# A change to a kernel

A Trainium2 kernel in raw Bass. Each change is traced through the code before it is run; then its result is given, and at the end why.

## The inputs

From the reference program:

~~~python
kernel_name = 'mk_xattn_seq_d2_seqx_r8_12c2cf'
~~~

The reference program's inputs, by name, type and shape:

~~~text
x: float32 [8, 256, 256]
ctx_2048: float32 [8, 64, 256]
mask_BxS2_ik0: int32 [8, 64]
L0_xattn_ln1_scale: float32 [256]
L0_xattn_ln1_offset: float32 [256]
L0_xattn_wq1: float32 [256, 2048]
L0_xattn_bq1: float32 [2048]
L0_xattn_wk1: float32 [256, 2048]
L0_xattn_bk1: float32 [2048]
L0_xattn_wv1: float32 [256, 2048]
L0_xattn_bv1: float32 [2048]
L0_xattn_wo1: float32 [2048, 256]
L0_xattn_bo1: float32 [256]
L0_xattn_bias_k1: float32 [1, 1, 16, 128]
L0_xattn_bias_v1: float32 [1, 1, 16, 128]
L0_xattn_ln2_scale: float32 [256]
L0_xattn_ln2_offset: float32 [256]
L0_xattn_wq2: float32 [256, 2048]
L0_xattn_bq2: float32 [2048]
L0_xattn_wk2: float32 [256, 2048]
L0_xattn_bk2: float32 [2048]
L0_xattn_wv2: float32 [256, 2048]
L0_xattn_bv2: float32 [2048]
L0_xattn_wo2: float32 [2048, 256]
L0_xattn_bo2: float32 [256]
L0_xattn_bias_k2: float32 [1, 1, 16, 128]
L0_xattn_bias_v2: float32 [1, 1, 16, 128]
L0_xattn_ln_mlp_scale: float32 [256]
L0_xattn_ln_mlp_offset: float32 [256]
L0_xattn_w_fc1: float32 [256, 1024]
L0_xattn_b_fc1: float32 [1024]
L0_xattn_w_fc2: float32 [1024, 256]
L0_xattn_b_fc2: float32 [256]
L1_xattn_q_w: float32 [256, 256]
L1_xattn_q_b: float32 [256]
L1_xattn_kv_w: float32 [256, 512]
L1_xattn_kv_b: float32 [512]
L1_xattn_out_w: float32 [256, 256]
L1_xattn_out_b: float32 [256]
L1_xattn_postnorm_w: float32 [256]
L1_xattn_mlp_w1: float32 [256, 1024]
L1_xattn_mlp_b1: float32 [1024]
L1_xattn_mlp_w2: float32 [1024, 256]
L1_xattn_mlp_b2: float32 [256]
~~~

## The kernel

This version passes the check below. Parts that the changes do not touch are left out, as marked.

~~~python
from contextlib import ExitStack
import concourse.bass as bass
from concourse import mybir
F32 = mybir.dt.float32
BF16 = mybir.dt.bfloat16
I32 = mybir.dt.int32
ALU = mybir.AluOpType
ACT = mybir.ActivationFunctionType
AX = mybir.AxisListType
P = 128
B, Q, T, D = 8, 256, 64, 256
H, K = 16, 128
DC = D // P
QT = Q // P
NU = B * QT
BT = B * T
T1 = T + 1
HT = H * T1
NG = 4
GC = HT // NG
F = 4 * D
FC = F // P
H1, DH = 16, 16
N1 = Q + T
LAYERS = 2
NPAIR = H // 2
# ... lines 27 to 30 left out
ROW_MASK = len(PRODUCTS) * DH
ROWS_1 = ROW_MASK + 1
ROWS_2 = ROW_MASK + 2
def build_program(nc, a, out):
    with ExitStack() as ctx:
        def sb(name, shape, dt=F32, c=ctx):
            return c.enter_context(nc.sbuf_tensor(name, shape, dt))
        sems = {}
        def sem(name):
# ... lines 40 to 46 stand in the diff
        mhalf = sb("mhalf", [P, 1])
        eps = sb("eps", [P, 2])
        tick = sb("tick", [P, 1])
# ... lines 50 to 53 left out
        z_sb = sb("z_sb", [P, 2, D])
        lnsc = sb("lnsc", [P, 4, 2, DC])
        b1c = sb("b1c", [P, 2, FC])
# ... lines 57 to 61 left out
        bkc = sb("bkc", [P, LAYERS, H], c=regA)
        bvc = sb("bvc", [P, LAYERS, H], c=regA)
# ... lines 64 to 68 left out
        kT = sb("kT", [P, 2, BT], c=regA)
        vT = sb("vT", [P, 2, BT], c=regA)
# ... lines 71 to 78 left out
        p_sb = sb("p_sb", [P, HT], c=regA)
        pn = sb("pn", [P, HT], c=regA)
        mx = sb("mx", [P, 2, H], c=regA)
# ... lines 82 to 84 left out
        pT = sb("pT", [P, NPAIR, P], c=regA)
# ... lines 86 to 88 left out
        y_sb = sb("y_sb", [P, NU, D], c=regB)
        hM = sb("hM", [P, 2, DC, 512], c=regB)
        gT = sb("gT", [P, 2, FC, 512], c=regB)
# ... lines 92 to 96 left out
        qbc = sb("qbc", [P, DC], c=regB)
        kbc = sb("kbc", [P, DC], c=regB)
        vbb = sb("vbb", [P, D], c=regB)
        obb = sb("obb", [P, D], c=regB)
# ... lines 101 to 104 left out
        latT = sb("latT", [P, DC, Q], c=regB)
        ctxd = sb("ctxd", [P, DC, 2, T], c=regB)
        proj = sb("proj", [P, 2, DC, N1], c=regB)
        part = sb("part", [P, 2, DC, 3, N1], BF16, c=regB)
        Qst = sb("Qst", [ROWS_2, 2, H1, Q], BF16, c=regB)
        Kst = sb("Kst", [ROWS_2, 2, H1, N1], BF16, c=regB)
        vlat = sb("vlat", [P, 2, 2, H1, 2, DH], c=regB)
        vctx = sb("vctx", [P, 2, H1, 2, DH], c=regB)
        mx1 = sb("mx1", [P, 2, QT, H1], c=regB)
        nmx = sb("nmx", [H1, 2, Q], BF16, c=regB)
        plat = gT[:].rearrange("p s (a i) n -> p s a i n", i=4)[:, 0]
        pctx = sb("pctx", [P, 2, 2, Q], c=regB)
        ssum = sb("ssum", [P, Q], c=regB)
        rsum = sb("rsum", [P, Q], c=regB)
        aT = sb("aT", [P, 4, Q], c=regB)
# ... lines 120 to 124 left out
        def wk_h(i, c):
            return wstage[:, i, c * K:(c + 1) * K]
        def wqT_h(i, m):
            return wstage[:, i, 256 + m * P:256 + (m + 1) * P]
        def wv_h(i, c):
            return wstage[:, i, 512 + c * K:512 + (c + 1) * K]
# ... lines 131 to 148 left out
        def wait(eng, s, value):
            if isinstance(value, int) and value <= 0:
                return
            eng.wait_ge(sem(s), value)
        @block.sync
        def _(sp):
            sp.dma_start(ctxT[:], a["ctxT"].rearrange("(c p) n -> p c n", p=P)).then_inc(sem("ctx_in"), 16)
# ... lines 156 to 163 left out
            def known(value):
                return value if isinstance(value, int) else sp.snap(sp.to_reg(value))
# ... lines 166 to 194 left out
            for layer in range(LAYERS):
                wait(sp, "av_mm", NU * layer)
                sp.dma_start(VWb[H:H + 1, :], a["bo"][layer:layer + 1, :]).then_inc(sem("bo_in"), 16)
                if layer == 0:
                    load_heads(0, 0)
                    small_loads()
                    sp.dma_start(x_sb[:], x_dram).then_inc(sem("x_in"), 16)
# ... lines 202 to 208 left out
            for n in range(2):
# ... lines 210 to 213 left out
                w1, w2 = mlpw[n]
                sp.dma_start(w1, a[f"w1_{n}"].rearrange("(c p) f -> p c f", p=P)).then_inc(sem(f"mlpw_in{n}"), 16)
# ... lines 216 to 224 left out
            for i in range(4):
                loads.append((ow[32 * i:32 * i + DH, :, :],
                              a["ow"].rearrange("(g i d) n -> i d g n", i=4, d=DH)[i]))
            for dst, src in loads:
                sp.dma_start(dst, src).then_inc(sem("l1w_in"), 16)
            L1_LOADS = 16 * len(loads)
# ... lines 231 to 247 stand in the diff
                for j, (jq, jk) in enumerate(PRODUCTS):
                    rows = slice(j * DH, (j + 1) * DH)
                    sp.dma_start(Qst[rows, s, :, :], qparts[s].rearrange("(h d) j q -> d h j q", d=DH)[:, :, jq, :]
                                 ).then_inc(sem(f"stack_in{s}"), 16)
                    sp.dma_start(Kst[rows, s, :, :], kparts[s].rearrange("(h d) j q -> d h j q", d=DH)[:, :, jk, :]
# ... lines 253 to 269 stand in the diff
            sp.wait_ge(sem("out_done"), 64)
        @block.gpsimd
        def _(pool):
            nc.gpsimd.memset(ident[:], 0.0).then_inc(sem("ident_zero"), 1)
# ... lines 274 to 302 left out
            def ctx_copy(b):
                wait(pool, "v_mm", b)
                for r in range(2):
                    last = nc.gpsimd.tensor_copy(ctxd[:, :, r, :], ctxT[:, :, bass.ds(b * T, T)])
                last.then_inc(sem("ctxd_done"), 1)
# ... lines 308 to 314 left out
        def _(pe):
            def mm(o, w, r, start=True, stop=True):
                return pe.matmul(o, w, r, start=start, stop=stop)
            pe.wait_ge(sem("ctx_in"), 16)
            pe.wait_ge(sem("ident_done"), 1)
            def kv_pair(layer, j):
                n = NPAIR * layer + j
                for i in range(2):
                    g = 2 * n + i
# ... lines 324 to 334 stand in the diff
                        mm(bank[4][:, m:m + 1], wqT_h(i, m), biaskc[:, layer, bass.ds(j * 2 + i, 1)])
                    for m in range(DC):
                        ins = mm(bank[4][:, 2 + m:3 + m], wo_h(i, m * P, (m + 1) * P), biasvc[:, layer, bass.ds(j * 2 + i, 1)])
                    ins.then_inc(sem("misc_mm"), 1)
# ... lines 339 to 345 stand in the diff
                    wait(pe, "vw_done", 4 * n + (1 if q == 3 else 0))
                    for e in range(2):
                        b = 2 * q + e
                        for i in range(2):
                            ins = mm(bank[(5, 6, 7, 5)[q]][64 * i:64 * i + 64, e * D:(e + 1) * D],
                                     vT[:, i, b * T:(b + 1) * T], wo_h(i))
# ... lines 352 to 372 left out
            def att_unit(layer, k2, s, qt, first=False, last=False):
# ... lines 374 to 376 left out
                wait(pe, "sub_done", n - 1)
# ... lines 378 to 402 left out
            def pv(layer, b, qt):
# ... lines 404 to 408 left out
                mm(bank[7][:, 0:D], pTb[0:H + 1, :], VWb[:], False, True).then_inc(sem("av_mm"), 1)
            pe.wait_ge(sem("small_in"), 16 * 9)
            for layer in range(LAYERS):
                if layer:
                    pe.wait_ge(sem("sub_done"), NU * layer)
# ... lines 414 to 423 left out
                pe.wait_ge(sem("vT_done"), H * (layer + 1))
                pe.wait_ge(sem("wk_done"), H * (layer + 1))
# ... lines 426 to 442 left out
            def mlp(n):
                w1, w2 = mlpw[n]
                u0 = NU * (LAYERS + n)
                def turn(t):
                    wait(pe, "hM_done", 2 * (4 * n + t))
                    for i in range(4):
                        pe.wait_ge(sem("z_done"), u0 + 4 * t + i + 1)
                        for m in range(DC):
                            ins = pe.transpose(bank[6 + m][:, i * P:(i + 1) * P], z_sb[:, i % 2, m * P:(m + 1) * P], ident[:])
                        ins.then_inc(sem("h_mm"), 1)
                def fc1(t):
                    pe.wait_ge(sem("hM_done"), 2 * (4 * n + t + 1))
                    for f in range(FC):
# ... lines 456 to 462 stand in the diff
                        r = 4 * (4 * n + t) + i
                        wait(pe, "fc2_done", r - 1)
                        for f in range(FC):
                            if i == 0:
                                pe.wait_ge(sem("gelu_done"), FC * (4 * n + t) + f + 1)
                            ins = mm(bank[4 + i % 2][:, 0:D], gT[:, t % 2, f, i * P:(i + 1) * P], w2[:, f, :], f == 0, f == FC - 1)
# ... lines 469 to 478 left out
            pe.wait_ge(sem("sub_done"), NU * LAYERS)
            pe.wait_ge(sem("pT_done"), 2 * NU * LAYERS)
# ... lines 481 to 564 stand in the diff
                        h = 4 * g + i
                        mm(o[i], vlat[:, s, c, h, :, :].rearrange("p r d -> p (r d)"), plat[:, g % 2, i, c * Q:(c + 1) * Q], c == 0, False)
                for i in range(4):
                    h = 4 * g + i
# ... lines 569 to 608 stand in the diff
            def kv_pair(layer, j):
                n = NPAIR * layer + j
                for i in range(2):
                    g = 2 * n + i
# ... lines 613 to 628 stand in the diff
                act.wait_ge(sem("h_mm"), n)
                if not (isinstance(n, int) and n <= 2):
                    act.wait_ge(sem("logit_mm"), n - 2)
                for m in range(DC):
                    ins = nc.scalar.activation(hT[:, qt, m, :], bank[6][:, m * P:(m + 1) * P], ACT.Identity,
                                               bias=lnsc[:, layer, 1, m:m + 1], scale=lnsc[:, layer, 0, m:m + 1])
                ins.then_inc(sem("hT_done"), 1)
            def turned_p(layer, b, qt):
                n = unit(layer, b, qt)
# ... lines 638 to 647 stand in the diff
                if not first:
                    turned_p(layer, b if qt else b - 1, 1 - qt)
                if not last:
                    turned_h(layer, b + (qt == 1), 1 - qt)
                act.wait_ge(sem("sub_done"), n)
# ... lines 653 to 656 left out
            for layer in range(LAYERS):
# ... lines 658 to 662 left out
                nc.scalar.activation(VWb[0:H, :], bank[4][0:H, 0:D], ACT.Copy).then_inc(sem("vwb_done"), 1)
# ... lines 664 to 672 left out
            def mlp(n, func):
                def turned(t):
                    u0 = NU * (LAYERS + n)
                    act.wait_ge(sem("h_mm"), u0 + 4 * t + 4)
# ... lines 677 to 683 stand in the diff
                for t in range(4):
                    for f in range(FC):
# ... lines 686 to 692 stand in the diff
            act.wait_ge(sem("av_mm"), NU * LAYERS)
# ... lines 694 to 713 stand in the diff
            V = nc.vector
            def row_stats(n, s, row):
                if not (isinstance(n, int) and n <= 2):
                    dve.wait_ge(sem("z_done"), n - 2)
                V.bn_stats(stats[:, s, :], row).then_inc(sem("stats_done"), 1)
# ... lines 719 to 727 left out
            def x_row(b, qt):
                return x_sb[:, bass.ds(b * QT + qt, 1), :].rearrange("p o d -> p (o d)")
            def kv_pair(layer, j):
                n = NPAIR * layer + j
                for i in range(2):
# ... lines 733 to 739 left out
                    V.tensor_reduce(u_sb[:, :, bass.ds(j * 2 + i, 1)].rearrange("p c o -> p (c o)"), uprod, AX.X, ALU.add
                                    ).then_inc(sem("usum_done"), 1)
                    dve.wait_ge(sem("misc_mm"), g + 1)
                    V.tensor_copy(miscc[:, :, bass.ds(j * 2 + i, 1)].rearrange("p c o -> p (c o)"), bank[4][:, 0:4]
                                  ).then_inc(sem("misc_done"), 1)
# ... lines 745 to 751 stand in the diff
                for m in range(DC):
                    ins = V.tensor_copy(WK5[:, m, :, :, T], miscc[:, m, :].unsqueeze(1).broadcast_to([P, B, H]))
                ins.then_inc(sem("wkb_done"), 1)
                for e in range(2):
# ... lines 756 to 759 left out
                    V.tensor_reduce(cconst[:, layer, e:e + 1], prod16[:], AX.X, ALU.add).then_inc(sem("prod16_done"), 1)
# ... lines 761 to 763 left out
                V.tensor_scalar(c3[:, :, 0:T], bank[0][0:H, :].rearrange("h (b t) -> h b t", t=T),
                                cconst[:, layer, 0:1], None, ALU.add).then_inc(sem("c_done"), 1)
                V.tensor_copy(c3[:, :, T], cconst[:, layer, 1:2].broadcast_to([H, B])).then_inc(sem("cp"), 1)
                dve.wait_ge(sem("c_done"), layer + 1)
                for j in range(3):
# ... lines 769 to 771 left out
                    if j < 2:
                        ins.then_inc(sem("cp"), 1)
                        dve.wait_ge(sem("cp"), n + 2)
                        V.tensor_tensor(c_sb, c_sb, c_parts[:, j, :], ALU.subtract).then_inc(sem("cp"), 1)
# ... lines 776 to 778 left out
            def residual(layer, b, qt):
                n = unit(layer, b, qt)
                dve.wait_ge(sem("av_mm"), n)
                V.tensor_tensor(x_row(b, qt), bank[7][:, 0:D], x_row(b, qt), ALU.add).then_inc(sem("resid_done"), 1)
            def att_unit(layer, b, qt, first=False, last=False):
                n = unit(layer, b, qt)
# ... lines 785 to 800 stand in the diff
                p3 = p_sb[:].rearrange("p (h t) -> p h t", t=T1)
                V.tensor_reduce(sm[:], p3, AX.X, ALU.add).then_inc(sem("sum_done"), 1)
                dve.wait_ge(sem("sum_done"), n)
                V.reciprocal(rs[:], sm[:]).then_inc(sem("rs_done"), 1)
# ... lines 805 to 807 left out
                V.tensor_tensor(pn[:, 0:NPAIR * P].rearrange("p (h t) -> p h t", t=T), p3[:, :, 0:T],
                                rs[:].unsqueeze(2).broadcast_to([P, H, T]), ALU.mult).then_inc(sem("pn_done"), 1)
# ... lines 810 to 835 left out
            def norms(n, src):
                def one(i):
# ... lines 838 to 844 left out
                def two(i):
# ... lines 846 to 854 left out
            ybuf = ssum
            def mlp(n, src, dst):
                one, two = norms(n, src)
# ... lines 858 to 860 left out
                def added(t):
                    for i in range(4):
                        u = 4 * t + i
                        r = 4 * (4 * n + t) + i
                        V.tensor_tensor(dst[:, u, :], dst[:, u, :], b2bc[:, n, :], ALU.add).then_inc(sem("bias_done"), 1)
# ... lines 866 to 868 left out
                        ins.then_inc(sem("fc2_done"), 1)
# ... lines 870 to 879 left out
            dve.wait_ge(sem("fc2_done"), 16)
# ... lines 881 to 884 left out
            V.tensor_scalar(mask_g[:], mask_f[:], 0.0, MASKED, ALU.is_equal, ALU.mult).then_inc(sem("mask_step"), 1)
# ... lines 886 to 913 stand in the diff
                        if j < 2:
                            ins.then_inc(sem("split_step"), 1)
                            dve.wait_ge(sem("split_step"), 8 * b + 4 * e + 2 * j + 1)
                            V.tensor_tensor(src, src, part[:, e, :, j, 0:width], ALU.subtract).then_inc(sem("split_step"), 1)
# ... lines 918 to 923 stand in the diff
                vb3 = vbb[:].rearrange("p (h d) -> p h d", d=DH)
# ... lines 925 to 972 stand in the diff
    import numpy as np
# ... lines 974 to 976 left out
    def cols(n, width=P):
# ... lines 978 to 1015 left out
~~~

## The check

Each version is built for the chip and then run in the instruction-level simulator with its race detector on. The run must end, and the outputs must be finite and agree with the reference within bounds. A version can fail by a data race, a semaphore race, a deadlock, NaN or inf, wrong values, a read of memory that it has not written, or a refusal by the build. The simulator fills memory that was never written with NaN and refuses most reads of bytes that still belong to an earlier tile.

## Change 1, to the kernel above

~~~diff
--- before.py
+++ after.py
@@ -40,7 +40,8 @@
             if name not in sems:
                 sems[name] = ctx.enter_context(nc.semaphore(name))
             return sems[name]
-        bank = [ctx.enter_context(nc.psum_tensor(f"bank{i}", [P, 512], F32)) for i in range(8)]
+        ps = ctx.enter_context(nc.psum_tensor("ps", [P, 8, 512], F32))
+        bank = [ps[:, i, :] for i in range(8)]
         x_sb = sb("x_sb", [P, NU, D])
         ctxT = sb("ctxT", [P, DC, BT])
         ident = sb("ident", [P, P])
@@ -231,17 +232,21 @@
             sp.wait_ge(sem("mask_done"), 1)
             sp.dma_start(mrows, mask_row[:]).then_inc(sem("mrows_out"), 16)
             sp.wait_ge(sem("mrows_out"), 16)
-            def stack_in(b, s):
-                made, written = known(b + 1), known((b + 1) * 64)
-                early = isinstance(b, int) and b < 2
-                lats, ctxs = (0, 0) if early else (known((b - 1) * H1), known((b - 1) * 4))
-                b = known(b)
+            def parts_out(k, s):
+                b = k * 2 + s
+                made, written, stacked = known(b + 1), known((b + 1) * 64), known(k * 16 * 13)
                 sp.wait_ge(sem("qpart_done"), made)
                 sp.wait_ge(sem("kpart_done"), made)
+                wait(sp, f"stack_in{s}", stacked)
                 for m in range(DC):
                     sp.dma_start(qparts[s, m * P:(m + 1) * P], part[:, 0, m, :, 0:Q]).then_inc(sem("parts_out"), 16)
                     sp.dma_start(kparts[s, m * P:(m + 1) * P], part[:, 1, m, :, :]).then_inc(sem("parts_out"), 16)
                 sp.wait_ge(sem("parts_out"), written)
+            def stack_in(k, s):
+                b = k * 2 + s
+                early = isinstance(b, int) and b < 2
+                lats, ctxs = (0, 0) if early else (known((b - 1) * 8), known((b - 1) * 4))
+                b = known(b)
                 wait(sp, "lat_mm", lats)
                 wait(sp, "ctxp_mm", ctxs)
                 settle()
@@ -253,17 +258,26 @@
                                  ).then_inc(sem(f"stack_in{s}"), 16)
                 sp.dma_start(Kst[ROW_MASK:ROW_MASK + 1, s, :, :],
                              mrows[bass.ds(b, 1), :].unsqueeze(1).broadcast_to([1, H1, N1])).then_inc(sem(f"stack_in{s}"), 16)
-            def max_in(b, s):
-                sp.wait_ge(sem("nmx_done"), b + 1)
+            def max_in(k, s):
+                made = known(k * 2 + s + 1)
+                sp.wait_ge(sem("nmx_done"), made)
                 sp.dma_start(Qst[ROWS_1:ROWS_2, s, :, :], nmx[:, s, :]).then_inc(sem(f"nmx_in{s}"), 16)
+            def l1_loads(k, last=False):
+                for s in range(2):
+                    if not last:
+                        parts_out(k + 1, s)
+                        stack_in(k + 1, s)
+                    if not (last and s == 1):
+                        max_in(k + s, 1 - s)
             sp.wait_ge(sem("ones_done"), 4)
-            def l1_loads(k):
-                for s in range(2):
-                    stack_in(k * 2 + s, s)
-                    max_in(k * 2 + s, s)
+            for s in range(2):
+                parts_out(0, s)
+                stack_in(0, s)
+            max_in(0, 0)
             l1_loads(0)
-            with sp.Fori(1, B // 2) as k:
+            with sp.Fori(1, B // 2 - 1) as k:
                 l1_loads(k)
+            l1_loads(B // 2 - 1, last=True)
             for n in range(4):
                 sp.wait_ge(sem("fc2_done"), 16 + 4 * (n + 1))
                 sp.dma_start(out_dram[:, 4 * n:4 * n + 4, :], x_sb[:, 4 * n:4 * n + 4, :]).then_inc(sem("out_done"), 16)
@@ -324,11 +338,11 @@
                     pe.wait_ge(sem(f"w_in{i}"), 32 * n + 32)
                     wait(pe, "kT_done", g)
                     for c in range(DC):
-                        ins = mm(bank[0][:], wk_h(i, c), ctxT[:, c, :], c == 0, c == DC - 1)
+                        ins = mm(bank[0], wk_h(i, c), ctxT[:, c, :], c == 0, c == DC - 1)
                     ins.then_inc(sem("k_mm"), 1)
                     wait(pe, "vT_done", g)
                     for c in range(DC):
-                        ins = mm(bank[1][:], wv_h(i, c), ctxT[:, c, :], c == 0, c == DC - 1)
+                        ins = mm(bank[1], wv_h(i, c), ctxT[:, c, :], c == 0, c == DC - 1)
                     ins.then_inc(sem("v0_mm"), 1)
                     wait(pe, "misc_done", g)
                     for m in range(DC):
@@ -339,7 +353,7 @@
                     wait(pe, "kT_done", g + 1)
                     wait(pe, "wk_done", g)
                     for m in range(DC):
-                        ins = mm(bank[2 + m][:], wqT_h(i, m), kT[:, i, :])
+                        ins = mm(bank[2 + m], wqT_h(i, m), kT[:, i, :])
                     ins.then_inc(sem("kfold_mm"), 1)
                 pe.wait_ge(sem("vT_done"), 2 * n + 2)
                 for q in range(4):
@@ -456,7 +470,7 @@
                         g = FC * (4 * n + t) + f
                         wait(pe, "gelu_done", g - 3)
                         for m in range(DC):
-                            ins = mm(bank[f % 4][:], w1[:, m, f * P:(f + 1) * P], hM[:, t % 2, m, :], m == 0, m == DC - 1)
+                            ins = mm(bank[f % 4], w1[:, m, f * P:(f + 1) * P], hM[:, t % 2, m, :], m == 0, m == DC - 1)
                         ins.then_inc(sem("fc1_mm"), 1)
                 def fc2(t):
                     for i in range(4):
@@ -481,84 +495,92 @@
             pe.wait_ge(sem("hT_done"), NU * LAYERS)
             pe.wait_ge(sem("resid_done"), NU * LAYERS)
             mlp(0)
-            def project(b):
+            def latents(k, s):
+                b = k * 2 + s
+                pe.wait_ge(sem("xlat_done"), b + 1)
+                if not (isinstance(b, int) and b < 2):
+                    pe.wait_ge(sem("nmx_done"), b - 1)
                 for u in range(2):
                     for m in range(DC):
-                        ins = pe.transpose(bank[0][:, m * Q + u * P:m * Q + (u + 1) * P],
-                                           x_sb_stage(u, m), ident[:])
+                        ins = pe.transpose(bank[0][:, m * Q + u * P:m * Q + (u + 1) * P], z_sb[:, u, m * P:(m + 1) * P], ident[:])
                 ins.then_inc(sem("lat_t_mm"), 1)
-            def x_sb_stage(u, m):
-                return xlat[:, u, m * P:(m + 1) * P]
-            xlat = z_sb
-            def stage_qkv(b):
-                n = b
-                pe.wait_ge(sem("xlat_done"), n + 1)
-                wait(pe, "proj_free", 8 * n)
-                project(b)
-                pe.wait_ge(sem("latT_done"), n + 1)
-                wait(pe, "proj_free", 8 * n)
+            def q_product(k, s):
+                b = k * 2 + s
+                pe.wait_ge(sem("latT_done"), b + 1)
+                if not (isinstance(b, int) and b < 3):
+                    pe.wait_ge(sem("y_read"), b - 2)
+                elif b:
+                    pe.wait_ge(sem("vc_done"), b)
                 for m in range(DC):
                     for c in range(DC):
                         ins = mm(bank[1][:, m * Q:(m + 1) * Q], qw[:, c, m * P:(m + 1) * P], latT[:, c, :], c == 0, c == DC - 1)
                 ins.then_inc(sem("q_mm"), 1)
+            def k_product(k, s):
+                b = k * 2 + s
                 for m in range(DC):
-                    pe.wait_ge(sem("proj_free"), 8 * n + (1 if m == 0 else 2))
+                    if m:
+                        pe.wait_ge(sem("q_read"), b + 1)
                     for c in range(DC):
                         mm(bank[m][:, 0:Q], kw[:, c, m * P:(m + 1) * P], latT[:, c, :], c == 0, c == DC - 1)
                     for c in range(DC):
                         ins = mm(bank[m][:, Q:N1], kw[:, c, m * P:(m + 1) * P], ctxT[:, c, bass.ds(b * T, T)], c == 0, c == DC - 1)
                     ins.then_inc(sem("kk_mm"), 1)
-                pe.wait_ge(sem("proj_free"), 8 * n + 3)
+            def v_product(k, s):
+                b = k * 2 + s
+                pe.wait_ge(sem("k_read"), 2 * b + 1)
                 for u in range(2):
                     for c in range(DC):
                         ins = mm(bank[0][:, u * D:(u + 1) * D], latT[:, c, u * P:(u + 1) * P], vw[:, c, :], c == 0, c == DC - 1)
                 ins.then_inc(sem("vl_mm"), 1)
-                pe.wait_ge(sem("proj_free"), 8 * n + 4)
-                pe.wait_ge(sem("ctxd_done"), n + 1)
+                pe.wait_ge(sem("k_read"), 2 * b + 2)
+                pe.wait_ge(sem("ctxd_done"), b + 1)
                 for c in range(DC):
                     ins = mm(bank[1][:, 0:D], ctxd[:, c, :, :].rearrange("p r t -> p (r t)"), vw[:, c, :], c == 0, c == DC - 1)
                 ins.then_inc(sem("v_mm"), 1)
-            def max_product(b, s, r):
+            def max_product(k, s, r):
+                b = k * 2 + s
                 qt, hp = r // 8, r % 8
-                n = b * 16 + r
-                wait(pe, "mx_done", n)
                 if r == 0:
-                    pe.wait_ge(sem(f"stack_in{s}"), 16 * 13 * half(b, s))
+                    pe.wait_ge(sem(f"stack_in{s}"), k * (16 * 13) + 16 * 13)
+                if r < 2:
+                    wait(pe, "plat_done", b * 8)
+                else:
+                    pe.wait_ge(sem("mx_done"), b * 16 + r - 1)
                 for i in range(2):
                     h = 2 * hp + i
-                    ins = mm(bank[2 + i][:, 0:N1], Qst[0:ROWS_1, s, h, qt * P:(qt + 1) * P], Kst[0:ROWS_1, s, h, :])
+                    ins = mm(bank[2 + 2 * (r % 2) + i][:, 0:N1], Qst[0:ROWS_1, s, h, qt * P:(qt + 1) * P], Kst[0:ROWS_1, s, h, :])
                 ins.then_inc(sem("max_mm"), 1)
-            def half(b, s):
-                return b // 2 + 1 if isinstance(b, int) else halves[s]
-            def turn_max(b, s):
+            def turn_max(k, s):
+                b = k * 2 + s
                 pe.wait_ge(sem("mx_done"), b * 16 + 16)
-                pe.wait_ge(sem("proj_free"), 8 * b + 5 + 8 * early(b))
+                pe.wait_ge(sem("vl_done"), b + 2 if not (isinstance(b, int) and b == B - 1) else B)
                 for qt in range(QT):
                     ins = pe.transpose(bank[0][0:H1, qt * P:(qt + 1) * P], mx1[:, s, qt, :], ident[:])
                 ins.then_inc(sem("mxt_mm"), 1)
-            def early(b):
-                return 0
-            def second_product(b, s, g):
+            def second_product(k, s, g):
+                b = k * 2 + s
                 if g == 0:
-                    pe.wait_ge(sem(f"nmx_in{s}"), 16 * half(b, s))
+                    pe.wait_ge(sem(f"nmx_in{s}"), k * 16 + 16)
                 wait(pe, "pctx_done", b * 4 + g)
                 for i in range(4):
                     h = 4 * g + i
                     ins = mm(bank[6][64 * (i % 2):64 * (i % 2) + 64, (i // 2) * Q:(i // 2 + 1) * Q],
                              Kst[0:ROWS_2, s, h, Q:N1], Qst[0:ROWS_2, s, h, :])
                 ins.then_inc(sem("ctxp_mm"), 1)
-                for i in range(4):
-                    h = 4 * g + i
-                    n = b * H1 + h
+                for e in range(2):
+                    n = b * 8 + 2 * g + e
                     wait(pe, "plat_done", n - 1)
-                    for c in range(2):
-                        ins = mm(bank[4 + i % 2][:, c * Q:(c + 1) * Q], Kst[0:ROWS_2, s, h, c * P:(c + 1) * P], Qst[0:ROWS_2, s, h, :])
+                    for i in range(2):
+                        h = 4 * g + 2 * e + i
+                        for c in range(2):
+                            ins = mm(bank[2 + 2 * e + i][:, c * Q:(c + 1) * Q], Kst[0:ROWS_2, s, h, c * P:(c + 1) * P], Qst[0:ROWS_2, s, h, :])
                     ins.then_inc(sem("lat_mm"), 1)
-            def values_product(b, s, g):
-                pe.wait_ge(sem("v_done"), b + 1)
-                pe.wait_ge(sem("plat_done"), b * H1 + 4 * g + 4)
+            def values_product(k, s, g):
+                b = k * 2 + s
+                pe.wait_ge(sem("vc_done"), b + 1)
+                pe.wait_ge(sem("plat_done"), b * 8 + 2 * g + 2)
                 pe.wait_ge(sem("pctx_done"), b * 4 + g + 1)
-                wait(pe, "av_free", b * 4 + g)
+                wait(pe, "aT_done", b * 4 + g)
                 o = [bank[7][32 * i:32 * i + 32, 0:Q] for i in range(4)]
                 for c in range(2):
                     for i in range(4):
@@ -569,40 +591,64 @@
                     rows = slice(64 * (i % 2), 64 * (i % 2) + 64)
                     ins = mm(o[i], vctx[rows, s, h, :, :].rearrange("p r d -> p (r d)"), pctx[rows, g % 2, i // 2, :], False, True)
                 ins.then_inc(sem("o_mm"), 1)
-            def out_product(b):
+            def out_product(k, s):
+                b = k * 2 + s
                 pe.wait_ge(sem("aT_done"), b * 4 + 4)
-                pe.wait_ge(sem("proj_free"), 8 * b + 6)
+                pe.wait_ge(sem("vc_done"), b + 3 if not (isinstance(b, int) and b > B - 3) else B)
                 for u in range(2):
                     for g in range(4):
                         ins = mm(bank[1][:, u * D:(u + 1) * D], aT[:, g, u * P:(u + 1) * P], ow[:, g, :], g == 0, g == 3)
                 ins.then_inc(sem("y_mm"), 1)
-            halves = [None, None]
-            def l1_batch(b, s):
-                stage_qkv(b)
-                for r in range(16):
-                    max_product(b, s, r)
-                turn_max(b, s)
-                for g in range(4):
-                    second_product(b, s, g)
-                    if g:
-                        values_product(b, s, g - 1)
-                values_product(b, s, 3)
-                out_product(b)
+            def l1_step(k, s, ahead=2):
+                one = (k + s, 1 - s)
+                two = (k + 1, s)
+                second_product(k, s, 0)
+                if ahead > 1:
+                    latents(*two)
+                second_product(k, s, 1)
+                values_product(k, s, 0)
+                if ahead > 1:
+                    q_product(*two)
+                second_product(k, s, 2)
+                values_product(k, s, 1)
+                if ahead > 1:
+                    k_product(*two)
+                second_product(k, s, 3)
+                values_product(k, s, 2)
+                if ahead:
+                    for r in range(2):
+                        max_product(*one, r)
+                values_product(k, s, 3)
+                if ahead > 1:
+                    v_product(*two)
+                if ahead:
+                    for r in range(2, 16):
+                        max_product(*one, r)
+                    turn_max(*one)
+                out_product(k, s)
             pe.wait_ge(sem("gelu_done"), FC * 4)
             pe.wait_ge(sem("hM_done"), 8)
             pe.wait_ge(sem("fc2_done"), 16)
             pe.wait_ge(sem("l1w_in"), 16 * 12)
             for s in range(2):
-                l1_batch(s, s)
-            with pe.Fori(1, B // 2) as k:
+                latents(0, s)
+                q_product(0, s)
+                k_product(0, s)
+                v_product(0, s)
+            for r in range(16):
+                max_product(0, 0, r)
+            turn_max(0, 0)
+            for s in range(2):
+                l1_step(0, s)
+            with pe.Fori(1, B // 2 - 1) as k:
                 for s in range(2):
-                    halves[s] = k + 1
-                    l1_batch(k * 2 + s, s)
-            pe.wait_ge(sem("proj_free"), 8 * B)
-            pe.wait_ge(sem("mx_done"), 16 * B)
-            pe.wait_ge(sem("plat_done"), H1 * B)
+                    l1_step(k, s)
+            for s in range(2):
+                l1_step(B // 2 - 1, s, ahead=1 - s)
+            pe.wait_ge(sem("y_read"), B)
+            pe.wait_ge(sem("plat_done"), 8 * B)
             pe.wait_ge(sem("pctx_done"), 4 * B)
-            pe.wait_ge(sem("av_free"), 4 * B)
+            pe.wait_ge(sem("aT_done"), 4 * B)
             mlp(1)
         @block.scalar
         def _(act):
@@ -613,16 +659,16 @@
                     act.wait_ge(sem("k_mm"), g + 1)
                     if not (isinstance(g, int) and g < 2):
                         act.wait_ge(sem("kfold_mm"), g - 1)
-                    nc.scalar.activation(kT[:, i, :], bank[0][:], ACT.Identity, bias=bkc[:, layer, bass.ds(j * 2 + i, 1)]
+                    nc.scalar.activation(kT[:, i, :], bank[0], ACT.Identity, bias=bkc[:, layer, bass.ds(j * 2 + i, 1)]
                                          ).then_inc(sem("kT_done"), 1)
                     act.wait_ge(sem("v0_mm"), g + 1)
                     wait(act, "vfold_mm", 4 * n)
-                    nc.scalar.activation(vT[:, i, :], bank[1][:], ACT.Identity, bias=bvc[:, layer, bass.ds(j * 2 + i, 1)]
+                    nc.scalar.activation(vT[:, i, :], bank[1], ACT.Identity, bias=bvc[:, layer, bass.ds(j * 2 + i, 1)]
                                          ).then_inc(sem("vT_done"), 1)
                 for q in range(4):
                     act.wait_ge(sem("vfold_mm"), 4 * n + q + 1)
                     nc.scalar.activation(VW[:, 2 * q:2 * q + 2, bass.ds(j, 1), :].rearrange("p b o d -> p b (o d)"),
-                                         bank[(5, 6, 7, 5)[q]][:].rearrange("p (b d) -> p b d", b=2), ACT.Copy
+                                         bank[(5, 6, 7, 5)[q]].rearrange("p (b d) -> p b d", b=2), ACT.Copy
                                          ).then_inc(sem("vw_done"), 1)
             def turned_h(layer, k, qt):
                 n = unit(layer, k, qt)
@@ -638,10 +684,10 @@
                 act.wait_ge(sem("p_mm"), 2 * n - 1)
                 wait(act, "av_mm", n - 1)
                 nc.scalar.activation(pTb[0:H, :], bank[7][0:H, D:D + P], ACT.Copy)
-                nc.scalar.activation(pT[:, 0:4, :], bank[4][:].rearrange("p (j q) -> p j q", j=4), ACT.Copy
+                nc.scalar.activation(pT[:, 0:4, :], bank[4].rearrange("p (j q) -> p j q", j=4), ACT.Copy
                                      ).then_inc(sem("pT_done"), 1)
                 act.wait_ge(sem("p_mm"), 2 * n)
-                nc.scalar.activation(pT[:, 4:8, :], bank[5][:].rearrange("p (j q) -> p j q", j=4), ACT.Copy
+                nc.scalar.activation(pT[:, 4:8, :], bank[5].rearrange("p (j q) -> p j q", j=4), ACT.Copy
                                      ).then_inc(sem("pT_done"), 1)
             def att_unit(layer, b, qt, first=False, last=False):
                 n = unit(layer, b, qt)
@@ -677,7 +723,7 @@
                     if t >= 2:
                         act.wait_ge(sem("fc1_mm"), FC * (4 * n + t - 1))
                     for m in range(DC):
-                        nc.scalar.activation(hM[:, t % 2, m, :], bank[6 + m][:], ACT.Identity,
+                        nc.scalar.activation(hM[:, t % 2, m, :], bank[6 + m], ACT.Identity,
                                              bias=lnsc[:, LAYERS + n, 1, m:m + 1], scale=lnsc[:, LAYERS + n, 0, m:m + 1]
                                              ).then_inc(sem("hM_done"), 1)
                 turned(0)
@@ -686,7 +732,7 @@
                         act.wait_ge(sem("fc1_mm"), FC * (4 * n + t) + f + 1)
                         if f == 0 and t >= 2:
                             act.wait_ge(sem("fc2_mm"), 4 * (4 * n + t - 1))
-                        nc.scalar.activation(gT[:, t % 2, f, :], bank[f % 4][:], func, bias=b1c[:, n, f:f + 1]
+                        nc.scalar.activation(gT[:, t % 2, f, :], bank[f % 4], func, bias=b1c[:, n, f:f + 1]
                                              ).then_inc(sem("gelu_done"), 1)
                     if t < 3:
                         turned(t + 1)
@@ -694,20 +740,30 @@
             act.wait_ge(sem("logit_mm"), NU * LAYERS)
             act.wait_ge(sem("resid_done"), NU * LAYERS)
             mlp(0, ACT.Gelu)
-            def l1_batch(b, s):
+            def latents(b):
+                wait(act, "lat_t_mm", b)
+                nc.scalar.activation(z_sb[:], x_sb[:, bass.ds(b * QT, QT), :], ACT.Copy).then_inc(sem("xlat_done"), 1)
+            def exponentials(b, ahead=True):
                 for g in range(4):
                     act.wait_ge(sem("ctxp_mm"), b * 4 + g + 1)
                     if not (isinstance(b, int) and b == 0 and g < 2):
                         act.wait_ge(sem("o_mm"), b * 4 + g - 1)
-                    nc.scalar.activation(pctx[:, g % 2, :, :], bank[6][:].rearrange("p (i q) -> p i q", i=2), ACT.Exp,
+                    nc.scalar.activation(pctx[:, g % 2, :, :], bank[6].rearrange("p (i q) -> p i q", i=2), ACT.Exp,
                                          scale=1.0 / DH).then_inc(sem("pctx_done"), 1)
-                    for i in range(4):
-                        act.wait_ge(sem("lat_mm"), b * H1 + 4 * g + i + 1)
-                        nc.scalar.activation(plat[:, g % 2, i, :], bank[4 + i % 2][:], ACT.Exp, scale=1.0 / DH
-                                             ).then_inc(sem("plat_done"), 1)
-            l1_batch(0, 0)
-            with act.Fori(1, B) as b:
-                l1_batch(b, 0)
+                    for e in range(2):
+                        act.wait_ge(sem("lat_mm"), b * 8 + 2 * g + e + 1)
+                        nc.scalar.activation(plat[:, g % 2, 2 * e:2 * e + 2, :], ps[:, 2 + 2 * e:4 + 2 * e, :], ACT.Exp,
+                                             scale=1.0 / DH).then_inc(sem("plat_done"), 1)
+                if ahead:
+                    latents(b + 3)
+            act.wait_ge(sem("fc2_done"), 16)
+            for b in range(3):
+                latents(b)
+            exponentials(0)
+            with act.Fori(1, B - 3) as b:
+                exponentials(b)
+            for b in range(B - 3, B):
+                exponentials(b, ahead=False)
             mlp(1, ACT.Gelu_apprx_tanh)
         @block.vector
         def _(dve):
@@ -745,7 +801,7 @@
                     dve.wait_ge(sem("kfold_mm"), g + 1)
                     for m in range(DC):
                         ins = V.tensor_copy(WK5[:, m, :, bass.ds(j * 2 + i, 1), 0:T].rearrange("p b o t -> p b (o t)"),
-                                            bank[2 + m][:].rearrange("p (b t) -> p b t", b=B))
+                                            bank[2 + m].rearrange("p (b t) -> p b t", b=B))
                     ins.then_inc(sem("wk_done"), 1)
             def key_constants(layer):
                 dve.wait_ge(sem("misc_done"), H * (layer + 1))
@@ -785,16 +841,13 @@
                 if not last:
                     row_stats(n + 2, qt, x_row(b + 1, qt))
                 dve.wait_ge(sem("logit_mm"), n)
-                s5 = [bank[g][:, 0:GC].rearrange("p (h t) -> p h t", t=T1) for g in range(NG)]
-                for g in range(NG):
-                    ins = V.tensor_reduce(mx[:, qt, g * 4:(g + 1) * 4], s5[g], AX.X, ALU.max)
-                ins.then_inc(sem("max_done"), 1)
+                s4 = ps[:, 0:NG, 0:GC].rearrange("p g (h t) -> p g h t", t=T1)
+                V.tensor_reduce(mx[:, qt, :].rearrange("p (g h) -> p g h", g=NG), s4, AX.X, ALU.max).then_inc(sem("max_done"), 1)
                 dve.wait_ge(sem("max_done"), n)
                 wait(dve, "pn_done", n - 1)
-                for g in range(NG):
-                    ins = V.tensor_tensor(p_sb[:, g * GC:(g + 1) * GC].rearrange("p (h t) -> p h t", t=T1), s5[g],
-                                          mx[:, qt, g * 4:(g + 1) * 4].unsqueeze(2).broadcast_to([P, 4, T1]), ALU.subtract)
-                ins.then_inc(sem("sub_done"), 1)
+                V.tensor_tensor(p_sb[:].rearrange("p (g h t) -> p g h t", g=NG, t=T1), s4,
+                                mx[:, qt, :].rearrange("p (g h) -> p g h", g=NG).unsqueeze(3).broadcast_to([P, NG, H // NG, T1]),
+                                ALU.subtract).then_inc(sem("sub_done"), 1)
                 if not last:
                     row_norm(n + 2, qt, x_row(b + 1, qt))
                 dve.wait_ge(sem("exp_done"), n)
@@ -886,28 +939,29 @@
             dve.wait_ge(sem("mask_step"), 2)
             V.tensor_copy(mask_row[:, Q:N1], mask_g[:]).then_inc(sem("mask_done"), 1)
             dve.wait_ge(sem("ones_done"), 4)
-            def step(b, i):
-                return b * 10 + i
-            def l1_batch(b, s):
-                wait(dve, "lat_t_mm", b)
-                for u in range(2):
-                    ins = V.tensor_copy(z_sb[:, u, :], x_row(b, u))
-                ins.then_inc(sem("xlat_done"), 1)
-                dve.wait_ge(sem("lat_t_mm"), b + 1)
-                wait(dve, "vl_mm", b)
-                V.tensor_copy(latT[:], bank[0][:].rearrange("p (c q) -> p c q", c=DC)).then_inc(sem("latT_done"), 1)
-                dve.wait_ge(sem("latT_done"), b + 1)
-                dve.wait_ge(sem("q_mm"), b + 1)
-                wait(dve, "parts_out", b * 64)
-                for m in range(DC):
-                    ins = V.tensor_scalar(proj[:, 0, m, 0:Q], bank[1][:, m * Q:(m + 1) * Q], qbc[:, m:m + 1], None, ALU.add)
-                ins.then_inc(sem("proj_free"), 2)
-                for m in range(DC):
-                    dve.wait_ge(sem("kk_mm"), b * 2 + m + 1)
-                    V.tensor_scalar(proj[:, 1, m, :], bank[m][:, 0:N1], kbc[:, m:m + 1], None, ALU.add
-                                    ).then_inc(sem("proj_free"), 1)
-                dve.wait_ge(sem("proj_free"), 8 * b + 4)
-                for e, width, name in ((0, Q, "qpart_done"), (1, N1, "kpart_done")):
+            def q_k_copies(k, s, part_of):
+                b = k * 2 + s
+                if part_of == 0:
+                    dve.wait_ge(sem("lat_t_mm"), b + 1)
+                    wait(dve, "vl_mm", b)
+                    V.tensor_copy(latT[:], bank[0].rearrange("p (c q) -> p c q", c=DC)).then_inc(sem("latT_done"), 1)
+                elif part_of == 1:
+                    dve.wait_ge(sem("q_mm"), b + 1)
+                    wait(dve, "qpart_done", b)
+                    for m in range(DC):
+                        ins = V.tensor_scalar(proj[:, 0, m, 0:Q], bank[1][:, m * Q:(m + 1) * Q], qbc[:, m:m + 1], None, ALU.add)
+                    ins.then_inc(sem("q_read"), 1)
+                elif part_of == 2:
+                    wait(dve, "kpart_done", b)
+                    for m in range(DC):
+                        dve.wait_ge(sem("kk_mm"), b * 2 + m + 1)
+                        V.tensor_scalar(proj[:, 1, m, :], bank[m][:, 0:N1], kbc[:, m:m + 1], None, ALU.add
+                                        ).then_inc(sem("k_read"), 1)
+                else:
+                    e, width, name, read = ((0, Q, "qpart_done", b + 1), (1, N1, "kpart_done", 2 * b + 2))[part_of - 3]
+                    if e == 0:
+                        wait(dve, "parts_out", b * 64)
+                    dve.wait_ge(sem("k_read" if e else "q_read"), read)
                     src = proj[:, e, :, 0:width]
                     for j in range(3):
                         ins = V.tensor_copy(part[:, e, :, j, 0:width], src)
@@ -918,6 +972,8 @@
                             dve.wait_ge(sem("split_step"), 8 * b + 4 * e + 2 * j + 2)
                         else:
                             ins.then_inc(sem(name), 1)
+            def v_copies(k, s):
+                b = k * 2 + s
                 if not (isinstance(b, int) and b < 2):
                     dve.wait_ge(sem("o_mm"), (b - 1) * 4)
                 dve.wait_ge(sem("vl_mm"), b + 1)
@@ -925,48 +981,80 @@
                 for u in range(2):
                     ins = V.tensor_tensor(vlat[:, s, u, :, 0, :], bank[0][:, u * D:(u + 1) * D].rearrange("p (h d) -> p h d", d=DH),
                                           vb3, ALU.add)
-                ins.then_inc(sem("proj_free"), 1)
+                ins.then_inc(sem("vl_done"), 1)
                 dve.wait_ge(sem("v_mm"), b + 1)
-                ins = V.tensor_tensor(vctx[:, s, :, 0, :], bank[1][:, 0:D].rearrange("p (h d) -> p h d", d=DH), vb3, ALU.add)
-                ins.then_inc(sem("v_done"), 1)
-                V.tensor_copy(ybuf[:, 0:1], vbb[:, 0:1]).then_inc(sem("proj_free"), 1)
-                for r in range(16):
+                V.tensor_tensor(vctx[:, s, :, 0, :], bank[1][:, 0:D].rearrange("p (h d) -> p h d", d=DH), vb3, ALU.add
+                                ).then_inc(sem("vc_done"), 1)
+            def maxima(k, s, rounds):
+                b = k * 2 + s
+                for r in rounds:
                     qt, hp = r // 8, r % 8
                     dve.wait_ge(sem("max_mm"), b * 16 + r + 1)
-                    for i in range(2):
-                        ins = V.tensor_reduce(mx1[:, s, qt, 2 * hp + i:2 * hp + i + 1], bank[2 + i][:, 0:N1], AX.X, ALU.max)
-                    ins.then_inc(sem("mx_done"), 1)
+                    V.tensor_reduce(mx1[:, s, qt, 2 * hp:2 * hp + 2], ps[:, 2 + 2 * (r % 2):4 + 2 * (r % 2), 0:N1], AX.X, ALU.max
+                                    ).then_inc(sem("mx_done"), 1)
+            def negated_maxima(k, s):
+                b = k * 2 + s
                 dve.wait_ge(sem("mxt_mm"), b + 1)
                 V.tensor_scalar(nmx[:, s, :], bank[0][0:H1, 0:Q], -1.0, None, ALU.mult).then_inc(sem("nmx_done"), 1)
-                for g in range(4):
-                    n = b * 4 + g
-                    dve.wait_ge(sem("o_mm"), n + 1)
-                    wait(dve, "aT_done", n)
-                    V.memset(tick[:], 0.0)
-                    V.stream_shuffle(ssum[:], bank[7][:, 0:Q], [DH + i % DH for i in range(32)]).then_inc(sem("ssum_done"), 1)
-                    dve.wait_ge(sem("ssum_done"), n + 1)
-                    V.reciprocal(rsum[:], ssum[:]).then_inc(sem("rsum_done"), 1)
-                    dve.wait_ge(sem("rsum_done"), n + 1)
-                    if g == 0:
-                        wait(dve, "y_mm", b)
-                    V.tensor_tensor(aT[:, g, :], bank[7][:, 0:Q], rsum[:], ALU.mult).then_inc(sem("aT_done"), 1)
-                    dve.wait_ge(sem("aT_done"), n + 1)
-                    V.tensor_copy(rsum[:, 0:1], ssum[:, 0:1]).then_inc(sem("av_free"), 1)
+            def normalised(k, s, g):
+                b = k * 2 + s
+                n = b * 4 + g
+                dve.wait_ge(sem("o_mm"), n + 1)
+                wait(dve, "aT_done", n)
+                V.memset(tick[:], 0.0)
+                V.stream_shuffle(ssum[:], bank[7][:, 0:Q], [DH + i % DH for i in range(32)]).then_inc(sem("ssum_done"), 1)
+                dve.wait_ge(sem("ssum_done"), n + 1)
+                V.reciprocal(rsum[:], ssum[:]).then_inc(sem("rsum_done"), 1)
+                dve.wait_ge(sem("rsum_done"), n + 1)
+                if g == 0:
+                    wait(dve, "y_mm", b)
+                V.tensor_tensor(aT[:, g, :], bank[7][:, 0:Q], rsum[:], ALU.mult).then_inc(sem("aT_done"), 1)
+            def output(k, s):
+                b = k * 2 + s
                 dve.wait_ge(sem("y_mm"), b + 1)
+                row = [y_sb[:, bass.ds(b * QT + u, 1), :].rearrange("p o d -> p (o d)") for u in range(2)]
                 for u in range(2):
-                    ins = V.tensor_tensor(y_sb[:, bass.ds(b * QT + u, 1), :].rearrange("p o d -> p (o d)"),
-                                          bank[1][:, u * D:(u + 1) * D], x_row(b, u), ALU.add)
-                ins.then_inc(sem("proj_free"), 2)
-                dve.wait_ge(sem("proj_free"), 8 * b + 8)
+                    ins = V.tensor_tensor(row[u], bank[1][:, u * D:(u + 1) * D], x_row(b, u), ALU.add)
+                ins.then_inc(sem("y_read"), 1)
+                dve.wait_ge(sem("y_read"), b + 1)
                 for u in range(2):
-                    ins = V.tensor_tensor(y_sb[:, bass.ds(b * QT + u, 1), :].rearrange("p o d -> p (o d)"),
-                                          y_sb[:, bass.ds(b * QT + u, 1), :].rearrange("p o d -> p (o d)"), obb[:], ALU.add)
+                    ins = V.tensor_tensor(row[u], row[u], obb[:], ALU.add)
                 ins.then_inc(sem("y_done"), 1)
+            def l1_step(k, s, ahead=2):
+                one = (k + s, 1 - s)
+                two = (k + 1, s)
+                def q_k(*parts):
+                    if ahead > 1:
+                        for p in parts:
+                            q_k_copies(*two, p)
+                q_k(0)
+                normalised(k, s, 0)
+                q_k(1, 3)
+                normalised(k, s, 1)
+                q_k(2, 4)
+                normalised(k, s, 2)
+                if ahead:
+                    maxima(*one, range(2))
+                normalised(k, s, 3)
+                if ahead > 1:
+                    v_copies(*two)
+                if ahead:
+                    maxima(*one, range(2, 16))
+                    negated_maxima(*one)
+                output(k, s)
             for s in range(2):
-                l1_batch(s, s)
-            with dve.Fori(1, B // 2) as k:
+                for p in (0, 1, 2, 3, 4):
+                    q_k_copies(0, s, p)
+                v_copies(0, s)
+            maxima(0, 0, range(16))
+            negated_maxima(0, 0)
+            for s in range(2):
+                l1_step(0, s)
+            with dve.Fori(1, B // 2 - 1) as k:
                 for s in range(2):
-                    l1_batch(k * 2 + s, s)
+                    l1_step(k, s)
+            for s in range(2):
+                l1_step(B // 2 - 1, s, ahead=1 - s)
             dve.wait_ge(sem("y_done"), B)
             mlp(1, y_sb, x_sb)
 def kernel(**inputs):
~~~

### Trace

1. The diff in order.
- PSUM: eight `bank` tensors become one `ps` [P, 8, 512] with `bank[i] = ps[:, i, :]`; later `bank[x][:]` becomes `bank[x]`.
- SP: `stack_in` splits into `parts_out` and `stack_in`; `max_in` runs one batch later; the last trip is peeled.
- PE: `project`/`stage_qkv`/`l1_batch` become a pipeline two batches ahead; `proj_free`, `av_free`, `v_done` become `q_read`, `k_read`, `vl_done`, `vc_done`, `y_read`; max rounds alternate banks 2,3 and 4,5; `lat_mm`, `plat_done` count 8 per batch.
- ACT: takes over the `z_sb` copy; one exponential covers two banks.
- DVE: attention max and subtract span four banks; layer 1 is split into pieces.

2. Operands of the `ps` views. `s4` is [P, 4, 4, 65] with steps 512, 65, 1: partition plus three free dims. `mx` viewed as (g h) is unsqueezed and broadcast to the same shape. Reduction over X leaves [P, 4, 4]. GC = 16*65/4 = 260, under 512. The input `ps` is the only PSUM operand in the subtract. `plat[:, g%2, 2e:2e+2, :]` against `ps[:, 2+2e:4+2e, :]` is [P, 2, 512] on both sides. ScalarE's free limit is 4K for PSUM; 1024 elements fit. Each matmul still writes one bank. The Trainium skill notes that trn2 permits one instruction to read several PSUM banks. These close.

3. Attention order: `max_done` was incremented by the last of four reduces; now by one. PE `att_unit` waits `sub_done`, unchanged in count. Closed.

4. PE/DVE prologue, b=0. ACT: `fc2_done` 16, then `latents(0)`: no wait; `x_sb` to `z_sb`, `xlat_done` 1. Does anything of mlp(0) still read `z_sb`? Its transposes precede `h_mm`, on which ACT's own `turned` waited through 4t+4; DVE writes of `z_sb` were before `z_done`. `fc2_done` covers the last adds; `x_sb` holds the rows if mlp(0) writes there, as `x_row` did before. `latents(1)` waits `lat_t_mm` 1.
PE `latents(0,0)`: bank 0, `lat_t_mm` 1. DVE part 0: `latT`, then part 1 waits `q_mm` 1. PE `q_product` b=0 waits `latT_done` 1. `k_product`: m=0 writes bank 0, whose latents DVE read (`latT_done`); m=1 waits `q_read` 1. `v_product` waits `k_read` 1 and 2. DVE in order 0,1,2,3,4 then `v_copies`. No cycle: part 2 needs only `kk_mm`.
Batch 1 `latents`: bank 0 must be free of the DVE `vl` read; PE waits only `xlat_done` 2 (b<2 skips `nmx_done`).

5. Does anything order PE `latents(0,1)` writing bank 0 behind DVE's `v_copies(0,0)` read of bank 0? PE's last DVE waits are `k_read` 2 and `ctxd_done` 1, in `v_product(0,0)`, both before `vl_done` 1. `xlat_done` 2 comes from ACT, which waits `lat_t_mm` 1, incremented by PE before the `v` product. So no edge from `vl_done` 1 reaches `latents(0,1)`. DVE reads `bank[0]` after `vl_mm` 1, and then PE proceeds with `ctxd` matmuls into bank 1 (two matmuls, 256 columns), then transposes into bank 0. DVE must meanwhile finish parts 3 and 4 (split steps) before even beginning `v_copies`: part 4 comes after `k_read` 2. Thus DVE is many instructions behind.

6. Could the omitted lines hold that order? `v_copies` shows a hidden line only at `vb3`'s preceding diff region; the PE functions `latents`, `v_product` and the prologue loop are printed whole. `latents` waits in full:
`pe.wait_ge(sem("xlat_done"), b + 1)` and, for b not below 2, `nmx_done`. ACT's chain: `wait(act, "lat_t_mm", b)` with b=1 only. `ctxd_done` is Pool: `ctx_copy(0)` has `wait(pool, "v_mm", b)` with 0 skipped; it tells nothing of DVE's `v_copies`.
Is it in the same Python-visible wait `wait(dve, "vl_mm", b)`? That holds DVE's `latT` copy behind PE, the opposite direction. Closed as a real gap, unless `q_product` guards earlier: it runs after `latents`, with `elif b: vc_done >= b`, which protects bank 1 only and comes too late for bank 0.

7. Effect of the gap. PE transposes batch 1's latents into `bank[0][:, m*Q+u*P ...]`, all 512 columns, the same bytes as the `vl` product. DVE later reads bank 0 for `vlat[0]` and would see transposed latents: wrong values, and a race on the same bank. With two engines on one bank unsynchronised, the Trainium skill on PSUM calls concurrent access a collision error; the detector sees an unordered write against a read.

8. The remaining places, briefly. Does `latents` for b=2 repeat the gap? In `l1_step(0,0)` it waits `nmx_done` 1, which DVE gives after `v_copies(0,1)`; bank 0 is free, and a middle trip b=4 waits `nmx_done` 3, after `v_copies` for batch 3. Only the prologue's b=1 lacks it.
`turn_max(0,0)` waits `vl_done` 2, so batch 1's `vl` read is done before bank 0 is rewritten. In `l1_step(0,0)` `turn_max` of b=1 waits `vl_done` 3, and the last, b=7, waits `vl_done` 8.
Bank 1: `out_product(0,0)` waits `vc_done` 3; `q_product` b=3 waits `y_read` 1. b=1 waits `vc_done` 1, as it should.
Banks 2 to 5: `max_product` rounds 0 and 1 wait `plat_done` 8b; round r from 2 waits `mx_done` 16b+r-1, the reader of round r-2. `second_product` n=8b waits `plat_done` 8b-1, and `turn_max` already waited `mx_done` 16b+16.

9. Deadlock question: could DVE or SP be stuck before this point? DVE part 3 for b=1 waits `parts_out` 64; SP `parts_out(0,0)` needs `qpart_done` 1 and `kpart_done` 1, both given by DVE earlier. SP `l1_loads(0)` for s=0 needs `qpart_done` 3 from `l1_step(0,0)`, which depends on `max_in(0,0)`, already issued. `max_in(0,1)` then needs `nmx_done` 2, whose rounds need `stack_in1` of the prologue. ACT `latents(3)` follows `exponentials(0)`, and waits `lat_t_mm` 3. No cycle appears. `settle()` is left out, so nothing is claimed of it.

10. Weighing: the pipeline's steady state has its edges, but in the prologue PE rewrites bank 0 with batch 1's transposes, while DVE's read of batch 0's value product is ordered after `vl_mm` only. The pair is unordered on every schedule, and DVE's long split chain puts the read late. Wrong `vlat` would follow, but a race detector should report the conflicting accesses to bank 0 first. The forecast is a data race in PSUM.

Verdict before the run: it fails with a data race (chance of passing: 6 in 100).

### Result

The version failed with a data race.

~~~text
PsumBankConflict: PSUM bank conflict (core 0): DVE READ(ps) and the earlier PE WRITE(ps) both use PSUM bank 0, partitions 0-31, and nothing orders them: the earlier instruction is PE instruction #1858 and engine DVE is only synchronized with PE instructions through #1852.
Prior Instruction I-2993 :  PE Matmult out=[dt.float32@ps_set+384:[[4096, 128], [1, 128]]] in=[dt.float32@ident_set:[[128, 128], [1, 128]], dt.float32@z_sb_set+384:[[512, 128], [1, 128]]] start_tensor_calc=True stop_tensor_calc=True is_transpose=True tile_size=(128, 128) tile_position=(0, 0)  update:S[lat_t_mm]++1
Current Instruction I-6465 : DVE TensorTensor wait:S[vl_mm]>=1 out=[dt.float32@vlat_set:[[2048, 128], [32, 16], [1, 16]]] in=[dt.float32@ps_set:[[4096, 128], [1, 256]], dt.float32@vbb_set:[[256, 128], [1, 256]]] op=AluOpType.add 
~~~

## Trying a fix

Step 5 found this. I-2993, PE #1858, writing `ps_set+384`, is the last transpose of `latents(0, 1)`; I-6465 is the `u = 0` add in `v_copies(0, 0)`, ordered through #1852 by `vl_mm` 1. The transposes need `vl_done` 1; later batches have `nmx_done`.

~~~diff
--- before.py
+++ after.py
@@ -501,4 +501,6 @@
                 if not (isinstance(b, int) and b < 2):
                     pe.wait_ge(sem("nmx_done"), b - 1)
+                else:
+                    wait(pe, "vl_done", b)
                 for u in range(2):
                     for m in range(DC):
~~~

Batch 0 skips the wait; batch 1 waits for `vl_done` 1, given after both reads of bank 0. No cycle follows: `v_copies(0, 0)` needs `vl_mm` 1, already issued by PE, and DVE's pieces before it need nothing from batch 1. The increment to 2 follows `vl_mm` 2, hence this wait. The printed counts of the steady state and the tail hold when recounted; the risk is a second fault that the early stop hid, perhaps in left-out lines. Chance of passing: 86 in 100.

The patched version passed the check.

The pass confirms that one wait orders batch 1's transposes after DVE's value reads; the patched version was not run on a chip. It cures the fault: `vl_done` 1 is the exact event needed, and batch 0 still skips the wait. It gives up the overlap of those prologue transposes with DVE's batch 0 work up to those reads. No other printed place needs the wait, since later batches wait on `nmx_done`.

## Why change 1 failed

The Trainium skill's PSUM page gives the rule: access by two engines to one bank and quadrant at the same time raises an error, and colliding reads are mostly wrong. If the transposes finish first instead, DVE reads latents as values. Neither outcome was run on a chip. Before the change, `wait(pe, "proj_free", 8 * n)` in `stage_qkv` held each later batch's transposes behind the previous batch's reads.

The trace in hindsight. The forecast was right. Steps 5 and 6 decided it: the waits that PE passes last before its batch 1 transposes were followed, and none leads back to `vl_done` 1.

Step 5 is false in one label: it counts `ctxd_done` among PE's DVE waits, but Pool increments it, as step 6 itself says. Step 6 is false that `v_copies` has a hidden line: the one line between the two hunks, `vb3 = ...`, is printed in the kernel. Step 1 is false where it lists `av_free` among the names that become `q_read` to `y_read`: PE's wait on `av_free` becomes a wait on `aT_done`, which the kernel had before. None of these slips changes the argument.

Step 8's claim that "Only the prologue's b=1 lacks it" is borne out by the patched version, which adds a wait for that batch alone; its pass also settles, for the simulator, the later bank reuse and step 9's deadlock question. Step 4's statement on earlier `z_sb` readers leaned partly on left-out DVE lines, and step 9 set aside `settle()`; neither bears on the verdict.

To carry over. When a kernel is pipelined across batches, check for each reused buffer, PSUM banks included, that the peeled first batches are also ordered after the previous reader, by a direct wait or through a chain of waits, especially where a steady-state wait is skipped for small b.
